# Moving the transposes of the normalised activations from the tensor engine to DMA transposes on the sync queue, and double-buffering the gate PSUM bank

A Trainium2 kernel in raw Bass for eight cores, reviewed for correctness before it was run.

## The reference

~~~python
import numpy as np
import jax
import jax.numpy as jnp
def _softmax(x, axis=-1):
    return jax.nn.softmax(x, axis=axis)
def _gelu(x):
    return jax.nn.gelu(x, approximate=True)
def _silu(x):
    return jax.nn.silu(x)
def _sigmoid(x):
    return jax.nn.sigmoid(x)
def _layernorm(x, axis=-1, eps=1e-5):
    m = jnp.mean(x, axis=axis, keepdims=True)
    v = jnp.var(x, axis=axis, keepdims=True)
    return (x - m) / jnp.sqrt(v + eps)
def _scatter_add(tgt, idx, src, axis=0):
    return tgt.at[idx].add(src)
def _segment_sum(src, seg, n):
    return jax.ops.segment_sum(src, seg, n)
kernel_name = 'mk_seq_postln_d1_jaxref_1024_255f34'
def setup_inputs(seed: int = 0):
    np.random.seed(seed)
    _w = jnp.asarray
    def _L0_attn_setup():
        import jax, jax.numpy as jnp
        import numpy as np
        D_MODEL = 1024
        N_HEADS = 16
        D_HEAD = D_MODEL // N_HEADS
        BLOCK = 128
        B, T = (2, 2048)
        def _flash_attention(Q, K, V, block_size, scale):
            Bb, H, Tt, d = Q.shape
            n_blocks = Tt // block_size
            Kb = K.reshape(Bb, H, n_blocks, block_size, d).transpose(2, 0, 1, 3, 4)
            Vb = V.reshape(Bb, H, n_blocks, block_size, d).transpose(2, 0, 1, 3, 4)
            starts = jnp.arange(n_blocks) * block_size
            q_pos = jnp.arange(Tt)
            def step(carry, xs):
                m, l, acc = carry
                kb, vb, st = xs
                scores = scale * jnp.einsum('bhtd,bhsd->bhts', Q, kb)
                kv_pos = st + jnp.arange(block_size)
                future = kv_pos[None, :] > q_pos[:, None]
                scores = jnp.where(future[None, None], -jnp.inf, scores)
                m_new = jnp.maximum(m, jnp.max(scores, axis=-1, keepdims=True))
                p = jnp.exp(scores - m_new)
                corr = jnp.exp(m - m_new)
                l = corr * l + jnp.sum(p, axis=-1, keepdims=True)
                acc = corr * acc + jnp.einsum('bhts,bhsd->bhtd', p, vb)
                return ((m_new, l, acc), None)
            m0 = jnp.full((Bb, H, Tt, 1), -jnp.inf, dtype=jnp.float32)
            l0 = jnp.zeros((Bb, H, Tt, 1), dtype=jnp.float32)
            a0 = jnp.zeros((Bb, H, Tt, d), dtype=jnp.float32)
            (m, l, acc), _ = jax.lax.scan(step, (m0, l0, a0), (Kb, Vb, starts))
            return acc / jnp.maximum(l, 1e-12)
        key = jax.random.key(seed)
        ks = jax.random.split(key, 5)
        x = jax.random.normal(ks[0], (B, T, D_MODEL), dtype=jnp.float32)
        def init_w(k):
            return jax.random.normal(k, (D_MODEL, D_MODEL), dtype=jnp.float32) / np.sqrt(D_MODEL).astype(np.float32)
        return {'x': x, 'Wq': init_w(ks[1]), 'Wk': init_w(ks[2]), 'Wv': init_w(ks[3]), 'Wo': init_w(ks[4])}
    _L0_attn_in = _L0_attn_setup()
    def _L0_ffn_setup():
        import jax, jax.numpy as jnp
        import numpy as np
        DIM = 1024
        HIDDEN = 3072
        SCALE = 1.0 / 127.0
        def _dequant(w_int, dtype):
            return w_int.astype(dtype) * jnp.asarray(SCALE, dtype)
        key = jax.random.key(seed)
        k_x, k_g, k_u, k_d = jax.random.split(key, 4)
        x = jax.random.normal(k_x, (4, 2048, DIM), dtype=jnp.float32)
        w_gate = jax.random.randint(k_g, (HIDDEN, DIM), -127, 128, dtype=jnp.int32)
        w_up = jax.random.randint(k_u, (HIDDEN, DIM), -127, 128, dtype=jnp.int32)
        w_down = jax.random.randint(k_d, (DIM, HIDDEN), -127, 128, dtype=jnp.int32)
        return {'x': x, 'w_gate': w_gate, 'w_up': w_up, 'w_down': w_down}
    _L0_ffn_in = _L0_ffn_setup()
    _d = {
        "L0_attn_x": _L0_attn_in["x"],
        "L0_attn_Wq": _L0_attn_in["Wq"],
        "L0_attn_Wk": _L0_attn_in["Wk"],
        "L0_attn_Wv": _L0_attn_in["Wv"],
        "L0_attn_Wo": _L0_attn_in["Wo"],
        "L0_ffn_w_gate": _L0_ffn_in["w_gate"],
        "L0_ffn_w_up": _L0_ffn_in["w_up"],
        "L0_ffn_w_down": _L0_ffn_in["w_down"],
    }
    _x0 = _d["L0_attn_x"]
    _d["L0_attn_x"] = jax.random.normal(jax.random.fold_in(jax.random.key(seed), 1), (4, 4096, 1024), dtype=_x0.dtype)
    del _x0
    return _d
def reference(L0_attn_x, L0_attn_Wq, L0_attn_Wk, L0_attn_Wv, L0_attn_Wo, L0_ffn_w_gate, L0_ffn_w_up, L0_ffn_w_down):
    def _L0_attn_ref(x, Wq, Wk, Wv, Wo):
        import jax, jax.numpy as jnp
        import numpy as np
        D_MODEL = 1024
        N_HEADS = 16
        D_HEAD = D_MODEL // N_HEADS
        BLOCK = 128
        B, T = (2, 2048)
        def _flash_attention(Q, K, V, block_size, scale):
            Bb, H, Tt, d = Q.shape
            n_blocks = Tt // block_size
            Kb = K.reshape(Bb, H, n_blocks, block_size, d).transpose(2, 0, 1, 3, 4)
            Vb = V.reshape(Bb, H, n_blocks, block_size, d).transpose(2, 0, 1, 3, 4)
            starts = jnp.arange(n_blocks) * block_size
            q_pos = jnp.arange(Tt)
            def step(carry, xs):
                m, l, acc = carry
                kb, vb, st = xs
                scores = scale * jnp.einsum('bhtd,bhsd->bhts', Q, kb)
                kv_pos = st + jnp.arange(block_size)
                future = kv_pos[None, :] > q_pos[:, None]
                scores = jnp.where(future[None, None], -jnp.inf, scores)
                m_new = jnp.maximum(m, jnp.max(scores, axis=-1, keepdims=True))
                p = jnp.exp(scores - m_new)
                corr = jnp.exp(m - m_new)
                l = corr * l + jnp.sum(p, axis=-1, keepdims=True)
                acc = corr * acc + jnp.einsum('bhts,bhsd->bhtd', p, vb)
                return ((m_new, l, acc), None)
            m0 = jnp.full((Bb, H, Tt, 1), -jnp.inf, dtype=jnp.float32)
            l0 = jnp.zeros((Bb, H, Tt, 1), dtype=jnp.float32)
            a0 = jnp.zeros((Bb, H, Tt, d), dtype=jnp.float32)
            (m, l, acc), _ = jax.lax.scan(step, (m0, l0, a0), (Kb, Vb, starts))
            return acc / jnp.maximum(l, 1e-12)
        Bx, Tx, _ = x.shape
        scale = 1.0 / np.sqrt(D_HEAD).astype(np.float32)
        def proj(W):
            y = jnp.einsum('btm,nm->btn', x, W)
            return y.reshape(Bx, Tx, N_HEADS, D_HEAD).transpose(0, 2, 1, 3)
        Q, K, V = (proj(Wq), proj(Wk), proj(Wv))
        O = _flash_attention(Q.astype(jnp.float32), K.astype(jnp.float32), V.astype(jnp.float32), BLOCK, scale)
        O = O.astype(x.dtype).transpose(0, 2, 1, 3).reshape(Bx, Tx, D_MODEL)
        return jnp.einsum('btm,nm->btn', O, Wo)
    def _L0_ffn_ref(x, w_gate, w_up, w_down):
        import jax, jax.numpy as jnp
        import numpy as np
        DIM = 1024
        HIDDEN = 3072
        SCALE = 1.0 / 127.0
        def _dequant(w_int, dtype):
            return w_int.astype(dtype) * jnp.asarray(SCALE, dtype)
        wg = _dequant(w_gate, x.dtype)
        wu = _dequant(w_up, x.dtype)
        wd = _dequant(w_down, x.dtype)
        gate = jnp.einsum('bsd,hd->bsh', x, wg)
        up = jnp.einsum('bsd,hd->bsh', x, wu)
        h = jax.nn.silu(gate) * up
        return jnp.einsum('bsh,dh->bsd', h, wd)
    x = L0_attn_x
    x = _layernorm(x + _L0_attn_ref(x, L0_attn_Wq, L0_attn_Wk, L0_attn_Wv, L0_attn_Wo), axis=-1)
    x = _layernorm(x + _L0_ffn_ref(x, L0_ffn_w_gate, L0_ffn_w_up, L0_ffn_w_down), axis=-1)
    return x
~~~

## The kernel before

This version passed the check below.

Parts that the change does not touch are left out, as marked.

~~~python
import numpy as np
import ml_dtypes
from contextlib import ExitStack
import concourse.bass as bass
import concourse.mybir as mybir
from concourse.bass_utils import run_bass_kernel_spmd
F32 = mybir.dt.float32
BF16 = mybir.dt.bfloat16
I32 = mybir.dt.int32
AF = mybir.ActivationFunctionType
AX = mybir.AxisListType
ALU = mybir.AluOpType
SBUF_BASE = 16512
FULL_CFG = dict(D=1024, NH=16, DH=64, HID=3072, T=4096, B=4,
                SCALE=0.125, QSCALE=1.0 / 127.0, EPS=1e-5)
def _own_blocks(cfg, parity):
    return [2 * j + parity for j in range(cfg["T"] // 256)]
def _key_blocks(cfg, parity):
    out = []
    for g in range(cfg["T"] // 1024):
        out += [8 * g + 2 * j + parity for j in range(4)]
        out += [8 * g + 2 * j + 1 - parity for j in range(4)]
# ... lines 23 to 29 left out
class Sem:
    def __init__(self, stack, nc, name):
        self.h = stack.enter_context(nc.semaphore(name))
# ... lines 33 to 51 left out
def build_program(cfg):
    D, NH, HID, T = cfg["D"], cfg["NH"], cfg["HID"], cfg["T"]
    NCH = D // 128
    NHC = HID // 128
    TOWN = T // 2
    NTS = T // 512
    NBANK = TOWN // 512
    NPASS = NH // 2
    NTT = TOWN // 128
    NWB = 4
    NPT = 8
    NOS = 2
    QS = cfg["QSCALE"]
    VW = 4 * 65
    EPS = float(cfg["EPS"])
    nc = bass.Bass("TRN2", target_bir_lowering=False, num_devices=1)
    pe, dve, act, pool, sp_q = nc.tensor, nc.vector, nc.scalar, nc.gpsimd, nc.sync
    xP = nc.dram_tensor("xP", [NTS, 128, NCH * 512], F32, kind="ExternalInput").ap()
    xtok = nc.dram_tensor("xtok", [TOWN, D], F32, kind="ExternalInput").ap()
    wqP = nc.dram_tensor("wqP", [NPASS, 128, NCH * 128], F32, kind="ExternalInput").ap()
    wkP = nc.dram_tensor("wkP", [NPASS, 128, NCH * 128], F32, kind="ExternalInput").ap()
    wvP = nc.dram_tensor("wvP", [NPASS // 2, 128, NCH * 256], F32, kind="ExternalInput").ap()
    woP = nc.dram_tensor("woP", [128, NCH * D], F32, kind="ExternalInput").ap()
    wguP = nc.dram_tensor("wguP", [NHC, 128, 2 * D], I32, kind="ExternalInput").ap()
    wdP = nc.dram_tensor("wdP", [128, NHC * D], I32, kind="ExternalInput").ap()
    maskd = nc.dram_tensor("maskd", [128, 3 * 512], BF16, kind="ExternalInput").ap()
    identd = nc.dram_tensor("identd", [128, 128], BF16, kind="ExternalInput").ap()
    selfd = nc.dram_tensor("selfd", [128, 4], F32, kind="ExternalInput").ap()
    yout = nc.dram_tensor("yout", [TOWN, D], F32, kind="ExternalOutput").ap()
    linvd = nc.dram_tensor("linvd", [NPASS * NBANK, 1024], F32, kind="Internal").ap()
    wgub = nc.dram_tensor("wgub", [NHC, 128, 2 * D], BF16, kind="Internal").ap()
    wdb = nc.dram_tensor("wdb", [128, NHC * D], BF16, kind="Internal").ap()
    KB = 1024
    st = ExitStack()
    with st:
        def region(offset):
# ... lines 88 to 101 left out
        at_a = region(A0)
        x1 = [at_a(f"x1_{t}", [128, D], F32) for t in range(NTT)]
        at_b = region(B0)
        ofm = at_b("ofm", [128, NCH * TOWN], BF16)
# ... lines 106 to 116 left out
        at_c = region(C0)
        ybf = [at_c(f"ybf{i}", [128, D], BF16) for i in range(3)]
        sgb = [at_c(f"sgb{i}", [128, 512], BF16) for i in range(2)]
        at_c = region(C0 + 24 * KB)
        x1T = [at_c(f"x1T{i}", [128, NCH * 512], BF16) for i in range(2)]
        at_c = region(C0 + 8 * KB)
        x1T += [at_c(f"x1T{i}", [128, NCH * 512], BF16) for i in range(2, 4)]
        at_c = region(C0 + 41 * KB)
        wgu = [at_c(f"wgu{i}", [128, 2 * D], BF16) for i in range(NWB)]
        at_d = region(D0)
        pt = [at_d(f"pt{i}", [128, 1024], BF16) for i in range(NPT)]
# ... lines 128 to 133 left out
        mk = at_f("mk", [128, 3 * 512], BF16)
        ident = at_f("ident", [128, 128], BF16)
        onesb = at_f("onesb", [128, 32], BF16)
        onesf = at_f("onesf", [128, 128], F32)
# ... lines 138 to 145 left out
        st6 = [at_f(f"st6_{i}", [128, 12], F32) for i in range(2)]
        mv = [at_f(f"mv{t}", [128, 8], F32) for t in range(NTT)]
        s_pe = Sem(st, nc, "s_pe")
        s_dve = Sem(st, nc, "s_dve")
        s_act = Sem(st, nc, "s_act")
        s_pool = Sem(st, nc, "s_pool")
        s_ini = Sem(st, nc, "s_ini")
        s_xb = [Sem(st, nc, f"s_xb{i}") for i in range(NTS)]
        s_wk = [Sem(st, nc, f"s_wk{i}") for i in range(2)]
        s_wq = [Sem(st, nc, f"s_wq{i}") for i in range(2)]
        s_wv = [Sem(st, nc, f"s_wv{i}") for i in range(2)]
        s_lc = [Sem(st, nc, f"s_lc{i}") for i in range(4)]
        s_lw = [Sem(st, nc, f"s_lw{i}") for i in range(4)]
        s_lb = [Sem(st, nc, "s_lb0")]
        s_wo = Sem(st, nc, "s_wo")
        s_x1 = [Sem(st, nc, f"s_x1{i}") for i in range(4)]
        s_wg = [Sem(st, nc, f"s_wg{i}") for i in range(NWB)]
        s_wd = [Sem(st, nc, f"s_wd{i}") for i in range(6)]
        s_out = Sem(st, nc, "s_out")
        s_cv = Sem(st, nc, "s_cv")
        dve.memset(onesb[:, :], 1.0)
        dve.memset(onesf[:, :], 1.0)
        dve.memset(epsc[:, :], EPS)
        for i in range(2):
            ones_at = vbuf[i][:, :].rearrange("p (k c) -> p k c", c=65)[:, :, 64:65]
            s_dve.inc(dve.memset(ones_at, 1.0))
        preset = s_dve.n
        preload_table_set(nc, "natural_log_exp_and_others")
        wk_at, wq_at, wv_at = {}, {}, {}
        def load_wk(p):
            wk_at[p] = s_wk[p % 2].inc(pool.dma_start(wkb[p % 2][:, :], wkP[p]), 16)
        def load_wq(p):
            wq_at[p] = s_wq[p % 2].inc(pool.dma_start(wqb[p % 2][:, :], wqP[p]), 16)
        def load_wv(v):
            wv_at[v] = s_wv[v % 2].inc(pool.dma_start(wvb[v % 2][:, :], wvP[v]), 16)
        def load_x(ts):
# ... lines 182 to 190 left out
        load_wv(1)
        wait(sp_q, s_xb[NTS - 1], 16)
        s_ini.inc(sp_q.dma_start(self4[:, :], selfd), 16)
        s_ini.inc(sp_q.dma_start(mk[:, :], maskd), 16)
        s_ini.inc(sp_q.dma_start(ident[:, :], identd), 16)
        att_ps = ExitStack()
        sps = [att_ps.enter_context(nc.psum_tensor(f"sps{i}", [128, 1024], F32))
               for i in range(2)]
        ops = att_ps.enter_context(nc.psum_tensor("ops", [65, 1024], F32))
        pp = [att_ps.enter_context(nc.psum_tensor(f"pp{i}", [128, 512], F32))
              for i in range(2)]
        PIECE, LAST, WAITS = 1, 2, 3
        pp_free = [0, 0]
        pp_turn = [0]
        opened = [None]
        midway = [False]
        def next_pp():
            if opened[0] is not None:
                return 1 - opened[0]["bank"]
            pp_turn[0] += 1
# ... lines 211 to 213 left out
        def k_group(p, ts):
            i = next_pp()
            wait(pe, s_dve, pp_free[i])
            wait(pe, s_wk[p % 2], wk_at[p])
            wait(pe, s_xb[ts], 16)
            for c in range(NCH):
                mm = pe.matmul(pp[i][:, :], wkb[p % 2][:, c * 128:(c + 1) * 128],
                               xb[ts][:, c * 512:(c + 1) * 512],
                               start=(c == 0), stop=(c == NCH - 1))
                if c < NCH - 1:
                    yield 1.0
            s_pe.inc(mm)
            wait(dve, s_pe, s_pe.n)
            s_dve.inc(dve.tensor_copy(kbuf[p % 2][:, ts * 512:(ts + 1) * 512], pp[i][:, :]))
            pp_free[i] = s_dve.n
            k_ready[p] = s_dve.n
            yield 1.0
        def q_group(p, g):
            i = next_pp()
            wait(pe, s_dve, pp_free[i])
            wait(pe, s_wq[p % 2], wq_at[p])
            wait(pe, s_xb[2 * g], 16)
            for c in range(NCH):
                mm = pe.matmul(pp[i][:, :], wqb[p % 2][:, c * 128:(c + 1) * 128],
                               xb[2 * g][:, c * 512:(c + 1) * 512],
                               start=(c == 0), stop=(c == NCH - 1))
                if c < NCH - 1:
                    yield 1.0
            s_pe.inc(mm)
            wait(dve, s_pe, s_pe.n)
            s_dve.inc(dve.tensor_scalar_mul(qbuf[p % 2][:, g * 512:(g + 1) * 512],
                                            pp[i][:, :], cfg["SCALE"]))
            pp_free[i] = s_dve.n
            q_ready[p] = s_dve.n
            yield 1.0
        def v_group(v, ts, half):
            i = next_pp()
            wait(pe, s_dve, pp_free[i])
            wait(pe, s_wv[v % 2], wv_at[v])
            wait(pe, s_xb[ts], 16)
            for b in range(2):
                t0 = (2 * half + b) * 128
                for c in range(NCH):
                    mm = pe.matmul(pp[i][:, b * 256:(b + 1) * 256],
                                   xb[ts][:, c * 512 + t0:c * 512 + t0 + 128],
                                   wvb[v % 2][:, c * 256:(c + 1) * 256],
                                   start=(c == 0), stop=(c == NCH - 1))
                    if b == 0 or c < NCH - 1:
                        yield 0.52
            s_pe.inc(mm)
            wait(dve, s_pe, s_pe.n)
            kb = ts * 4 + half * 2
            dst = vbuf[v % 2][:, kb * VW:(kb + 2) * VW].rearrange(
                "p (k c) -> p k c", c=65)[:, :, 0:64]
            src = pp[i][:, :].rearrange("p (k c) -> p k c", c=64)
            s_dve.inc(dve.tensor_copy(dst, src))
            pp_free[i] = s_dve.n
            v_ready[v] = s_dve.n
            yield 0.52
        def turn_on(new):
# ... lines 274 to 280 left out
            if new is not None:
                wait(pe, s_dve, pp_free[new["bank"]])
            for c in range(NCH):
                for group, r in ((new, slice(0, 64)), (old, slice(64, 128))):
# ... lines 285 to 304 left out
        def k_begin(p, ts):
# ... lines 306 to 312 left out
            return turn_on(dict(mms=mms, finish=finish,
                                waits=[(s_wk[p % 2], wk_at[p])] if ts == 0 else []))
        def q_begin(p, g):
            def finish(bank):
# ... lines 317 to 322 left out
            return turn_on(dict(mms=mms, finish=finish,
                                waits=[(s_wq[p % 2], wq_at[p])] if g == 0 else []))
        def v_begin(v, ts, half):
            def finish(bank):
# ... lines 327 to 337 left out
            return turn_on(dict(mms=mms, finish=finish,
                                waits=[(s_wv[v % 2], wv_at[v])] if half == 0 else []))
        sq_free = [0]
        sq_at = [0, 0]
# ... lines 342 to 353 left out
        def norms(p, part, slices=(0, 1, 2, 3)):
            i = next_pp()
            wait(pe, s_dve, max(pp_free[i], sq_at[0], preset))
            for j in range(4):
                mm = pe.matmul(pp[i][32 * j:32 * j + 32, :], onesb[:, :],
# ... lines 359 to 375 left out
        def gather_max(p):
            i = next_pp()
            wait(pe, s_dve, max(pp_free[i], sq_at[1]))
            e8_free[0] = s_pe.inc(pe.matmul(pp[i][:, 0:8], onesf[:, :], e8[:, :],
                                            start=True, stop=True))
# ... lines 381 to 386 left out
        def roots(p):
            wait(act, s_dve, sq_at[1])
            s_act.inc(act.activation(kq[:, 2:4], kq[:, 0:2], AF.Ln))
            wait(act, s_act, s_act.n)
            act_c[0] = s_act.inc(act.activation(kq[:, 0:2], kq[:, 2:4], AF.Exp, scale=0.5))
            wait(dve, s_act, s_act.n)
# ... lines 393 to 415 left out
        VALUES = [7, 7, 8, 7, 7, 8, 4]
# ... lines 417 to 541 left out
        def scores(j):
# ... lines 543 to 557 left out
            s_pe.inc(mm)
            wait(act, s_pe, s_pe.n)
            if s["opens"]:
                wait(act, s_dve, c_ready[p])
            if s["late"] and s["first"]:
                wait(act, s_dve, c_ready["all"])
            exp_at[j] = s_act.inc(act.activation(pt[j % NPT][:, :], buf[:, :], AF.Exp,
                                                 bias=cbias[(p + s["late"]) % 2][:, 0:1]))
            pt_at[j] = (s_act, s_act.n)
        def masks(j):
# ... lines 568 to 576 left out
            if stride == 1:
                tv = t.rearrange("p (h q) -> p h q", h=2)[:, :, 0:128]
                mv_ = m[:, 0:256].rearrange("p (h q) -> p h q", h=2)
            else:
                tv = t.rearrange("p (h b q) -> p h b q", h=2, q=128)[:, :, 0:4:stride // 128, :]
                mv_ = m.rearrange("p (h b q) -> p h b q", h=2, q=128)
            s_dve.inc(dve.tensor_mul(tv, tv, mv_))
            pt_at[j] = (s_dve, s_dve.n)
        def values(j, half_turn, turn_of_heads):
# ... lines 586 to 588 left out
            if half_turn == 0:
# ... lines 590 to 592 left out
                if s["opens"] or s["mask"]:
                    while v_done.get(p // 2, 0) < 4 * (s["g"] + 1):
                        next(work)
                    if v_seen.get(p // 2, 0) < v_ready[p // 2]:
                        v_seen[p // 2] = v_ready[p // 2]
                        wait(pe, s_dve, v_ready[p // 2])
            for kb, q0, w, so in s["segs"]:
                for half in range(2):
                    h = half ^ turn_of_heads
                    r = slice(64 * half, 64 * half + 64)
                    c0 = kb * VW + (2 * (p % 2) + h) * 65
                    mm = pe.matmul(ops[:, h * 512 + q0:h * 512 + q0 + w],
                                   vt[r, c0:c0 + 65],
                                   pt[j % NPT][r, h * 512 + so:h * 512 + so + w],
                                   start=(s["first"] and half_turn == 0),
                                   stop=(s["last"] and half_turn == 1),
                                   skip_group_check=True)
            pv_at[j] = s_pe.inc(mm)
        ostg_free = [0] * NOS
        lb_free = [0]
        def unit_out(u, j):
# ... lines 614 to 617 left out
            i = u % 4
            wait(sp_q, s_dve, s_dve.n)
            s_lc[i].inc(sp_q.dma_start(lcol[i][:, :], o[64:65, :]), 16)
        def unit_recip(u):
            i = u % 4
            wait(dve, s_lc[i], s_lc[i].n)
            wait(dve, s_lw[i], s_lw[i].n)
            s_dve.inc(dve.reciprocal(rcol[i][:, :], lcol[i][:, :]))
            wait(sp_q, s_dve, s_dve.n)
            s_lw[i].inc(sp_q.dma_start(
                linvd[u:u + 1, :].rearrange("o (p f) -> (o p) f", f=8), rcol[i][:, :]), 16)
            wait(sp_q, s_lw[i], s_lw[i].n)
            k = 0
            wait(sp_q, s_pool, lb_free[k])
            s_lb[k].inc(sp_q.dma_start(
                lb[k][:, :], linvd[u:u + 1, :].partition_broadcast(64)), 16)
        def unit_scale(u):
# ... lines 635 to 645 left out
        def unit_ready(u):
            wo_ready[u] = scaled[u]
        def moments(t, h, ready):
            xv = x1[t][:, h * 512:(h + 1) * 512]
            wait(dve, s_dve, ready)
            s_dve.inc(dve.bn_stats(st6[t % 2][:, 6 * h:6 * h + 6], xv))
        def mean_var(t):
            m = mv[t]
            wait(dve, s_dve, s_dve.n)
            s_dve.inc(dve.bn_aggr(m[:, 0:2], st6[t % 2][:, :]))
            wait(dve, s_dve, s_dve.n)
            return s_dve.inc(dve.tensor_scalar_mul(m[:, 4:5], m[:, 0:1], -1.0))
        ybf_free = [0] * 3
        ybf_at, x1T_at, ln_ready = {}, {}, {}
        early_next = [0]
        turned = [0]
        over = [False]
        def rstd_early(t):
            m = mv[t]
            wait(act, s_dve, ln_ready[t])
            s_act.inc(act.activation(m[:, 5:6], m[:, 1:2], AF.Ln, bias=epsc[:, 0:1]))
            wait(act, s_act, s_act.n)
            ln_ready[t] = s_act.inc(act.activation(m[:, 2:3], m[:, 5:6], AF.Exp, scale=-0.5))
        def ybf_early(t):
            m = mv[t]
            wait(dve, s_act, ln_ready[t])
            s_dve.inc(dve.tensor_mul(m[:, 3:4], m[:, 4:5], m[:, 2:3]))
            wait(dve, s_dve, s_dve.n)
            wait(dve, s_pe, ybf_free[t % 3])
            n = s_dve.inc(dve.tensor_scalar(ybf[t % 3][:, :], x1[t][:, :], m[:, 2:3], m[:, 3:4],
                                            ALU.mult, ALU.add))
            ybf_at[t] = (s_dve, n)
        def early_half(t, h):
            g = t // 4
            def finish(bank):
                if h == 0:
                    wait(dve, s_x1[g], 64)
                xv = x1[t][:, h * 512:(h + 1) * 512]
                free = s_dve.inc(dve.tensor_add(xv, bank[:, :], xv))
                moments(t, h, free)
                if h == 1:
                    ln_ready[t] = mean_var(t)
                    pending.append((tick[0] + 3, lambda: rstd_early(t)))
                    pending.append((tick[0] + 5, lambda: ybf_early(t)))
                    pending.sort(key=lambda e: e[0])
                return free
            waits = []
            if t % 4 == 0 and h == 0:
                waits = [(s_pool, max(wo_ready[p * NBANK + g] for p in range(NPASS))),
                         (s_wo, s_wo.n)]
            mms = [(slice(0, 512), ofm[:, kc * TOWN + t * 128:kc * TOWN + t * 128 + 128],
                    wob[:, kc * D + h * 512:kc * D + h * 512 + 512]) for kc in range(NCH)]
            return turn_on(dict(mms=mms, finish=finish, waits=waits))
        def early_turn(t):
            g, k = t // 4, t % 4
            i = next_pp()
            wait(pe, ybf_at[t][0], ybf_at[t][1])
            wait(pe, s_dve, pp_free[i])
            tp = pp[i][:, :].bitcast(BF16)
            for c in range(NCH):
                mm = pe.transpose(tp[:, c * 128:(c + 1) * 128],
                                  ybf[t % 3][:, c * 128:(c + 1) * 128], ident[:, :])
            ybf_free[t % 3] = s_pe.inc(mm)
            wait(dve, s_pe, s_pe.n)
            dst = x1T[g][:, :].rearrange("p (c q) -> p c q", c=NCH)[:, :, k * 128:(k + 1) * 128]
            n = s_dve.inc(dve.tensor_copy(dst, tp.rearrange("p (c q) -> p c q", c=NCH)))
            x1T_at[g] = (s_dve, n)
            pp_free[i] = n
            yield LAST
        def early_tiles():
            while early_next[0] < 8 and not over[0]:
                t = early_next[0]
                if (NPASS - 1) * NBANK + t // 4 not in wo_ready:
                    yield WAITS
                    continue
                early_next[0] += 1
                yield from early_half(t, 0)
                yield from early_half(t, 1)
                while turned[0] <= t - 2 and not over[0]:
                    if turned[0] in ybf_at:
                        turned[0] += 1
                        yield from early_turn(turned[0] - 1)
                    else:
                        yield WAITS
            yield from turn_on(None)
        def settle(now):
            while pending and pending[0][0] <= now:
                pending.pop(0)[1]()
        def look_ahead(j):
            if j >= NJ:
                return
            while plan[j]["p"] not in c_ready:
                next(work)
            while plan[j]["late"] and "all" not in c_ready:
                next(work)
            scores(j)
        def finished(j):
            done = plan[j]
            if done["last"]:
                u = done["unit"]
                unit_out(u, j)
                late = (6, 13) if done["g"] == NBANK - 1 else (8, 20)
                pending.append((tick[0] + late[0], lambda u=u: unit_recip(u)))
                pending.append((tick[0] + late[0], lambda u=u: unit_scale(u)))
                pending.append((tick[0] + late[1], lambda u=u: unit_ready(u)))
                pending.sort(key=lambda e: e[0])
            if done["p"] < NPASS - 1 and j % 13 == 12:
                convert_piece()
            n = j - (NJ - 136)
            if 0 <= n < 32 and n % 8 == 2:
                wait(pool, s_pe, s_pe.n)
                wo_load(2 + n // 8)
        NJ = len(plan)
        periods = []
        for first in (j for j in range(NJ) if plan[j]["first"]):
# ... lines 761 to 763 left out
            for n in range(parts):
                size = -(-left // (parts - n))
                periods.append(list(range(j, j + size)))
                j += size
                left -= size
        periods += [[], []]
        LIGHT = [(19, 20), (19, 20), (), (19, 20), (19, 20), (),
# ... lines 771 to 776 left out
        for n, now in enumerate(periods):
            heads = n % 2
            tick[0] = now[-1] if now else NJ
            new_bank = bool(fresh) and plan[fresh[0]]["first"] and fresh[0] > 0
            if begun:
                wait(pe, s_pe, pv_at[begun[-1]])
            pieces_now = 2
            if now and n % 24 in LIGHT[plan[now[0]]["p"]]:
                pieces_now = 1
            def seconds(steps):
# ... lines 787 to 796 left out
            if new_bank:
                seconds(begun)
                following(now[:1])
                settle(tick[0])
                more = fill(1)
                following(now[1:2])
                if more and pieces_now > 1:
                    fill(1)
                firsts(fresh)
                following(now[2:])
            else:
                seconds(begun[:2])
                following(now[:1])
# ... lines 810 to 812 left out
                firsts(fresh[2:])
                settle(tick[0])
                more = fill(1)
                bank_next = bool(now) and plan[now[0]]["first"]
                if not bank_next:
                    following(now[1:][-1:])
                if more and pieces_now > 1:
                    fill(1)
                if bank_next:
                    following(now[1:][-1:])
            begun, fresh = fresh, now
        over[0] = True
        for _ in work:
            pass
        settle(NJ + 5)
        att_pe = s_pe.n
        att_act = exp_at[NJ - 1]
        att_dve = s_dve.n
        att_ps.close()
        dps = [[st.enter_context(nc.psum_tensor(f"dps{i}_{h}", [128, 512], F32))
                for h in range(2)] for i in range(2)]
        ups = [st.enter_context(nc.psum_tensor(f"ups{i}", [128, 512], F32)) for i in range(2)]
        gps = st.enter_context(nc.psum_tensor("gps", [128, 512], F32))
        tps = st.enter_context(nc.psum_tensor("tps", [128, 1024], BF16))
        dps_free = [[(s_act, att_act)] * 2, [(s_act, att_act)] * 2]
        tps_free = [(s_dve, att_dve)]
        def rstd_shift(t, ready):
            m = mv[t]
            wait(act, s_dve, ready)
            s_act.inc(act.activation(m[:, 5:6], m[:, 1:2], AF.Ln, bias=epsc[:, 0:1]))
            wait(act, s_act, s_act.n)
            s_act.inc(act.activation(m[:, 2:3], m[:, 5:6], AF.Exp, scale=-0.5))
            wait(act, s_act, s_act.n)
            s_act.inc(act.activation(m[:, 3:4], m[:, 4:5], AF.Identity, scale=m[:, 2:3]))
            wait(act, s_act, s_act.n)
        def out_proj(t):
            g, i = t // 4, t % 2
            if t % 4 == 0:
                wait(pe, s_pool, max(wo_ready[p * NBANK + g] for p in range(NPASS)))
                if t == 0:
                    wait(pe, s_wo, s_wo.n)
            for h in range(2):
                wait(pe, dps_free[i][h][0], dps_free[i][h][1])
                for kc in range(NCH):
                    mm = pe.matmul(dps[i][h][:, :],
                                   ofm[:, kc * TOWN + t * 128:kc * TOWN + t * 128 + 128],
                                   wob[:, kc * D + h * 512:kc * D + h * 512 + 512],
                                   start=(kc == 0), stop=(kc == NCH - 1))
                s_pe.inc(mm)
                wait(dve, s_pe, s_pe.n)
                if h == 0:
                    wait(dve, s_x1[t // 4], s_x1[t // 4].n)
                xv = x1[t][:, h * 512:(h + 1) * 512]
                s_dve.inc(dve.tensor_add(xv, dps[i][h][:, :], xv))
                dps_free[i][h] = (s_dve, s_dve.n)
                moments(t, h, s_dve.n)
            ln_ready[t] = mean_var(t)
        def normalised(t):
            rstd_shift(t, ln_ready[t])
            wait(act, s_pe, ybf_free[t % 3])
            n = s_act.inc(act.activation(ybf[t % 3][:, :], x1[t][:, :], AF.Identity,
                                         bias=mv[t][:, 3:4], scale=mv[t][:, 2:3]))
            ybf_at[t] = (s_act, n)
        def turn(t):
            g, k = t // 4, t % 4
            wait(pe, ybf_at[t][0], ybf_at[t][1])
            wait(pe, tps_free[0][0], tps_free[0][1])
            for c in range(NCH):
                mm = pe.transpose(tps[:, c * 128:(c + 1) * 128],
                                  ybf[t % 3][:, c * 128:(c + 1) * 128], ident[:, :])
            ybf_free[t % 3] = s_pe.inc(mm)
            wait(act, s_pe, s_pe.n)
            dst = x1T[g][:, :].rearrange("p (c q) -> p c q", c=NCH)[:, :, k * 128:(k + 1) * 128]
            src = tps[:, :].rearrange("p (c q) -> p c q", c=NCH)
            x1T_at[g] = (s_act, s_act.inc(act.copy(dst, src)))
            tps_free[0] = (s_act, s_act.n)
        wgu_free = [att_pe] * NWB
        wgu_at = {}
        wgu_next = [0]
        def load_wgu():
            n = wgu_next[0]
            if n >= NBANK * NHC:
                return
            i = n % NWB
            wait(pool, s_pe, wgu_free[i])
            wgu_at[n] = s_wg[i].inc(pool.dma_start(wgu[i][:, :], wgub[n % NHC]), 16)
            wgu_next[0] += 1
        wd_next = [0]
        def load_wd():
            n = wd_next[0]
            if n < 6:
                s_wd[n].inc(pool.dma_start(wd[:, n * 4 * D:(n + 1) * 4 * D],
                                           wdb[:, n * 4 * D:(n + 1) * 4 * D]), 16)
                wd_next[0] += 1
        wait(pool, s_cv, s_cv.n)
        for _ in range(NWB):
            load_wgu()
        settle(NJ + 100)
        for t in range(early_next[0], NTT):
            out_proj(t)
            while turned[0] <= t - 2:
                turn(turned[0])
                turned[0] += 1
            if t < NTT - 1:
                normalised(t)
            else:
                rstd_early(t)
                ybf_early(t)
        wo_done = s_pe.n
        wait(pool, s_pe, wo_done)
        gps_free = [0]
        ups_free = [0, 0]
        sgb_free = [0, 0]
        h_at = {}
        h_free = [0]
        def gate_up(g):
            xt = x1T[g]
            wait(pe, x1T_at[g][0], x1T_at[g][1])
            for hc in range(NHC):
                n = g * NHC + hc
                i = n % NWB
                j = hc % 2
                wait(pe, s_wg[i], wgu_at[n])
                if n == 0:
                    wait(pe, s_dve, max(pp_free))
                wait(pe, s_dve, ups_free[j])
                for c in range(NCH):
                    mm = pe.matmul(ups[j][:, :], wgu[i][:, D + c * 128:D + (c + 1) * 128],
                                   xt[:, c * 512:(c + 1) * 512],
                                   start=(c == 0), stop=(c == NCH - 1))
                s_pe.inc(mm)
                wait(pe, s_act, gps_free[0])
                for c in range(NCH):
                    mm = pe.matmul(gps[:, :], wgu[i][:, c * 128:(c + 1) * 128],
                                   xt[:, c * 512:(c + 1) * 512],
                                   start=(c == 0), stop=(c == NCH - 1))
                g_done = wgu_free[i] = s_pe.inc(mm)
                wait(act, s_pe, g_done)
                wait(act, s_dve, sgb_free[j])
                gps_free[0] = s_act.inc(act.activation(sgb[j][:, :], gps[:, :], AF.Silu, scale=QS))
                wait(dve, s_pe, max(wgu_free[i], h_free[0]))
                wait(dve, s_act, s_act.n)
                h_at[hc] = s_dve.inc(dve.scalar_tensor_tensor(
                    hbuf[:, hc * 512:(hc + 1) * 512], ups[j][:, :], QS * QS, sgb[j][:, :],
                    op0=ALU.mult, op1=ALU.mult))
                ups_free[j] = s_dve.n
                sgb_free[j] = s_dve.n
                load_wgu()
                if hc % 2 == 0:
                    load_wd()
        ln2_ready = {}
        def finish_tile(t):
            rstd_shift(t, ln2_ready[t])
            if t == NTT - 1:
                both = s_act.n
                s_act.inc(act.activation(x1[t][:, 0:512], x1[t][:, 0:512], AF.Identity,
                                         bias=mv[t][:, 3:4], scale=mv[t][:, 2:3]))
                wait(sp_q, s_act, s_act.n)
                s_out.inc(sp_q.dma_start(yout[t * 128:(t + 1) * 128, 0:512],
                                         x1[t][:, 0:512]), 16)
                wait(dve, s_act, both)
                s_dve.inc(dve.tensor_scalar(x1[t][:, 512:D], x1[t][:, 512:D], mv[t][:, 2:3],
                                            mv[t][:, 3:4], ALU.mult, ALU.add))
                wait(sp_q, s_dve, s_dve.n)
                s_out.inc(sp_q.dma_start(yout[t * 128:(t + 1) * 128, 512:D],
                                         x1[t][:, 512:D]), 16)
                return
            s_act.inc(act.activation(x1[t][:, :], x1[t][:, :], AF.Identity,
                                     bias=mv[t][:, 3:4], scale=mv[t][:, 2:3]))
            wait(sp_q, s_act, s_act.n)
            s_out.inc(sp_q.dma_start(yout[t * 128:(t + 1) * 128, :], x1[t][:, :]), 16)
        def down(g):
            preload_table_set(nc, "natural_log_exp_and_others")
            for k in range(4):
                t = 4 * g + k
                i = t % 2
                for h in range(2):
                    wait(pe, dps_free[i][h][0], dps_free[i][h][1])
                    for hc in range(NHC):
                        if k == 0 and h == 0:
                            wait(pe, s_dve, h_at[hc])
                            if g == 0 and hc % 4 == 0:
                                wait(pe, s_wd[hc // 4], 16)
                        mm = pe.matmul(dps[i][h][:, :],
                                       hbuf[:, hc * 512 + k * 128:hc * 512 + k * 128 + 128],
                                       wd[:, hc * D + h * 512:hc * D + h * 512 + 512],
                                       start=(hc == 0), stop=(hc == NHC - 1))
                    s_pe.inc(mm)
                    wait(dve, s_pe, s_pe.n)
                    xv = x1[t][:, h * 512:(h + 1) * 512]
                    wait(dve, ybf_at[t][0], ybf_at[t][1])
                    s_dve.inc(dve.scalar_tensor_tensor(xv, xv, mv[t][:, 2:3], dps[i][h][:, :],
                                                       op0=ALU.mult, op1=ALU.add))
                    dps_free[i][h] = (s_dve, s_dve.n)
                    moments(t, h, s_dve.n)
                ln2_ready[t] = mean_var(t)
                if g > 0:
                    finish_tile(t - 4)
                if g == NBANK - 1:
                    finish_tile(t)
            h_free[0] = s_pe.n
        for g in range(NBANK):
            preload_table_set(nc, "silu_and_others")
            gate_up(g)
            while turned[0] < NTT:
                turn(turned[0])
                turned[0] += 1
            down(g)
        wait(sp_q, s_out, s_out.n)
    return nc
def make_core_inputs(cfg, x, wq, wk, wv, wo, wg, wu, wd):
    bf = ml_dtypes.bfloat16
    tril = np.triu(np.ones((128, 128), np.float32))
    D, HID, T = cfg["D"], cfg["HID"], cfg["T"]
    nch, nhc, npass = D // 128, HID // 128, cfg["NH"] // 2
    def rows_by_chunk(w, cols):
        n = w.shape[0] // cols
        return np.ascontiguousarray(
            w.T.reshape(nch, 128, n, cols).transpose(2, 1, 0, 3)).reshape(n, 128, nch * cols)
    wqP = rows_by_chunk(wq, 128)
    wkP = rows_by_chunk(wk, 128)
    wvP = rows_by_chunk(wv, 256)
# ... lines 1035 to 1045 left out
    for c in range(2 * cfg["B"]):
# ... lines 1047 to 1054 left out
        maskv = np.concatenate([tril] * 4 + [other] * 4 + [tril, other] * 2, axis=1).astype(bf)
        in_maps.append(dict(
            xP=xP, xtok=np.ascontiguousarray(x[b][cols]), wqP=wqP, wkP=wkP, wvP=wvP,
            woP=woP, wguP=wguP, wdP=wdP, maskd=maskv, identd=identv, selfd=selfv))
    return in_maps
def assemble_output(cfg, results):
    T, D, B = cfg["T"], cfg["D"], cfg["B"]
# ... lines 1062 to 1081 left out
~~~

## The change

The change takes the 128x128 transposes that build `x1T` off the tensor engine and issues them as eight DMA transposes per token tile on the sync queue, counted by a new semaphore `s_tr`. This removes the PSUM round trip and the evacuation copies on the vector and scalar engines. The `turned` bookkeeping goes away because each tile is queued for transposition as soon as its `ybf` is due. The bank that held `tps` becomes a second gate accumulator, so the gate matmuls of one hidden chunk no longer wait for the Silu of the chunk before.

~~~diff
--- before.py
+++ after.py
@@ -162,8 +162,9 @@
         s_wg = [Sem(st, nc, f"s_wg{i}") for i in range(NWB)]
         s_wd = [Sem(st, nc, f"s_wd{i}") for i in range(6)]
         s_out = Sem(st, nc, "s_out")
         s_cv = Sem(st, nc, "s_cv")
+        s_tr = Sem(st, nc, "s_tr")
         dve.memset(onesb[:, :], 1.0)
         dve.memset(onesf[:, :], 1.0)
         dve.memset(epsc[:, :], EPS)
         for i in range(2):
@@ -657,9 +658,8 @@
             return s_dve.inc(dve.tensor_scalar_mul(m[:, 4:5], m[:, 0:1], -1.0))
         ybf_free = [0] * 3
         ybf_at, x1T_at, ln_ready = {}, {}, {}
         early_next = [0]
-        turned = [0]
         over = [False]
         def rstd_early(t):
             m = mv[t]
             wait(act, s_dve, ln_ready[t])
@@ -670,9 +670,9 @@
             m = mv[t]
             wait(dve, s_act, ln_ready[t])
             s_dve.inc(dve.tensor_mul(m[:, 3:4], m[:, 4:5], m[:, 2:3]))
             wait(dve, s_dve, s_dve.n)
-            wait(dve, s_pe, ybf_free[t % 3])
+            wait(dve, s_tr, ybf_free[t % 3])
             n = s_dve.inc(dve.tensor_scalar(ybf[t % 3][:, :], x1[t][:, :], m[:, 2:3], m[:, 3:4],
                                             ALU.mult, ALU.add))
             ybf_at[t] = (s_dve, n)
         def early_half(t, h):
@@ -686,8 +686,9 @@
                 if h == 1:
                     ln_ready[t] = mean_var(t)
                     pending.append((tick[0] + 3, lambda: rstd_early(t)))
                     pending.append((tick[0] + 5, lambda: ybf_early(t)))
+                    pending.append((tick[0] + 6, lambda n=s_pe.n: turn(t, n)))
                     pending.sort(key=lambda e: e[0])
                 return free
             waits = []
             if t % 4 == 0 and h == 0:
@@ -695,24 +696,18 @@
                          (s_wo, s_wo.n)]
             mms = [(slice(0, 512), ofm[:, kc * TOWN + t * 128:kc * TOWN + t * 128 + 128],
                     wob[:, kc * D + h * 512:kc * D + h * 512 + 512]) for kc in range(NCH)]
             return turn_on(dict(mms=mms, finish=finish, waits=waits))
-        def early_turn(t):
+        def turn(t, ready):
             g, k = t // 4, t % 4
-            i = next_pp()
-            wait(pe, ybf_at[t][0], ybf_at[t][1])
-            wait(pe, s_dve, pp_free[i])
-            tp = pp[i][:, :].bitcast(BF16)
+            wait(sp_q, ybf_at[t][0], ybf_at[t][1])
+            wait(sp_q, s_pe, ready)
             for c in range(NCH):
-                mm = pe.transpose(tp[:, c * 128:(c + 1) * 128],
-                                  ybf[t % 3][:, c * 128:(c + 1) * 128], ident[:, :])
-            ybf_free[t % 3] = s_pe.inc(mm)
-            wait(dve, s_pe, s_pe.n)
-            dst = x1T[g][:, :].rearrange("p (c q) -> p c q", c=NCH)[:, :, k * 128:(k + 1) * 128]
-            n = s_dve.inc(dve.tensor_copy(dst, tp.rearrange("p (c q) -> p c q", c=NCH)))
-            x1T_at[g] = (s_dve, n)
-            pp_free[i] = n
-            yield LAST
+                s_tr.inc(sp_q.dma_start_transpose(
+                    x1T[g][:, c * 512 + k * 128:c * 512 + k * 128 + 128],
+                    ybf[t % 3][:, c * 128:(c + 1) * 128]), 16)
+            ybf_free[t % 3] = s_tr.n
+            x1T_at[g] = s_tr.n
         def early_tiles():
             while early_next[0] < 8 and not over[0]:
                 t = early_next[0]
                 if (NPASS - 1) * NBANK + t // 4 not in wo_ready:
@@ -720,14 +715,8 @@
                     continue
                 early_next[0] += 1
                 yield from early_half(t, 0)
                 yield from early_half(t, 1)
-                while turned[0] <= t - 2 and not over[0]:
-                    if turned[0] in ybf_at:
-                        turned[0] += 1
-                        yield from early_turn(turned[0] - 1)
-                    else:
-                        yield WAITS
             yield from turn_on(None)
         def settle(now):
             while pending and pending[0][0] <= now:
                 pending.pop(0)[1]()
@@ -826,17 +815,14 @@
             pass
         settle(NJ + 5)
         att_pe = s_pe.n
         att_act = exp_at[NJ - 1]
-        att_dve = s_dve.n
         att_ps.close()
         dps = [[st.enter_context(nc.psum_tensor(f"dps{i}_{h}", [128, 512], F32))
                 for h in range(2)] for i in range(2)]
         ups = [st.enter_context(nc.psum_tensor(f"ups{i}", [128, 512], F32)) for i in range(2)]
-        gps = st.enter_context(nc.psum_tensor("gps", [128, 512], F32))
-        tps = st.enter_context(nc.psum_tensor("tps", [128, 1024], BF16))
+        gps = [st.enter_context(nc.psum_tensor(f"gps{i}", [128, 512], F32)) for i in range(2)]
         dps_free = [[(s_act, att_act)] * 2, [(s_act, att_act)] * 2]
-        tps_free = [(s_dve, att_dve)]
         def rstd_shift(t, ready):
             m = mv[t]
             wait(act, s_dve, ready)
             s_act.inc(act.activation(m[:, 5:6], m[:, 1:2], AF.Ln, bias=epsc[:, 0:1]))
@@ -868,25 +854,12 @@
                 moments(t, h, s_dve.n)
             ln_ready[t] = mean_var(t)
         def normalised(t):
             rstd_shift(t, ln_ready[t])
-            wait(act, s_pe, ybf_free[t % 3])
+            wait(act, s_tr, ybf_free[t % 3])
             n = s_act.inc(act.activation(ybf[t % 3][:, :], x1[t][:, :], AF.Identity,
                                          bias=mv[t][:, 3:4], scale=mv[t][:, 2:3]))
             ybf_at[t] = (s_act, n)
-        def turn(t):
-            g, k = t // 4, t % 4
-            wait(pe, ybf_at[t][0], ybf_at[t][1])
-            wait(pe, tps_free[0][0], tps_free[0][1])
-            for c in range(NCH):
-                mm = pe.transpose(tps[:, c * 128:(c + 1) * 128],
-                                  ybf[t % 3][:, c * 128:(c + 1) * 128], ident[:, :])
-            ybf_free[t % 3] = s_pe.inc(mm)
-            wait(act, s_pe, s_pe.n)
-            dst = x1T[g][:, :].rearrange("p (c q) -> p c q", c=NCH)[:, :, k * 128:(k + 1) * 128]
-            src = tps[:, :].rearrange("p (c q) -> p c q", c=NCH)
-            x1T_at[g] = (s_act, s_act.inc(act.copy(dst, src)))
-            tps_free[0] = (s_act, s_act.n)
         wgu_free = [att_pe] * NWB
         wgu_at = {}
         wgu_next = [0]
         def load_wgu():
@@ -909,26 +882,24 @@
             load_wgu()
         settle(NJ + 100)
         for t in range(early_next[0], NTT):
             out_proj(t)
-            while turned[0] <= t - 2:
-                turn(turned[0])
-                turned[0] += 1
             if t < NTT - 1:
                 normalised(t)
             else:
                 rstd_early(t)
                 ybf_early(t)
+            turn(t, att_pe)
         wo_done = s_pe.n
         wait(pool, s_pe, wo_done)
-        gps_free = [0]
+        gps_free = [0, 0]
         ups_free = [0, 0]
         sgb_free = [0, 0]
         h_at = {}
         h_free = [0]
         def gate_up(g):
             xt = x1T[g]
-            wait(pe, x1T_at[g][0], x1T_at[g][1])
+            wait(pe, s_tr, x1T_at[g])
             for hc in range(NHC):
                 n = g * NHC + hc
                 i = n % NWB
                 j = hc % 2
@@ -940,17 +911,17 @@
                     mm = pe.matmul(ups[j][:, :], wgu[i][:, D + c * 128:D + (c + 1) * 128],
                                    xt[:, c * 512:(c + 1) * 512],
                                    start=(c == 0), stop=(c == NCH - 1))
                 s_pe.inc(mm)
-                wait(pe, s_act, gps_free[0])
+                wait(pe, s_act, gps_free[j])
                 for c in range(NCH):
-                    mm = pe.matmul(gps[:, :], wgu[i][:, c * 128:(c + 1) * 128],
+                    mm = pe.matmul(gps[j][:, :], wgu[i][:, c * 128:(c + 1) * 128],
                                    xt[:, c * 512:(c + 1) * 512],
                                    start=(c == 0), stop=(c == NCH - 1))
                 g_done = wgu_free[i] = s_pe.inc(mm)
                 wait(act, s_pe, g_done)
                 wait(act, s_dve, sgb_free[j])
-                gps_free[0] = s_act.inc(act.activation(sgb[j][:, :], gps[:, :], AF.Silu, scale=QS))
+                gps_free[j] = s_act.inc(act.activation(sgb[j][:, :], gps[j][:, :], AF.Silu, scale=QS))
                 wait(dve, s_pe, max(wgu_free[i], h_free[0]))
                 wait(dve, s_act, s_act.n)
                 h_at[hc] = s_dve.inc(dve.scalar_tensor_tensor(
                     hbuf[:, hc * 512:(hc + 1) * 512], ups[j][:, :], QS * QS, sgb[j][:, :],
@@ -1013,11 +984,8 @@
             h_free[0] = s_pe.n
         for g in range(NBANK):
             preload_table_set(nc, "silu_and_others")
             gate_up(g)
-            while turned[0] < NTT:
-                turn(turned[0])
-                turned[0] += 1
             down(g)
         wait(sp_q, s_out, s_out.n)
     return nc
 def make_core_inputs(cfg, x, wq, wk, wv, wo, wg, wu, wd):
~~~

## The check

The check is the build for the chip, then a run in the instruction-level simulator with its race detector on. The run must end, and the outputs must be finite and agree with the reference within bounds. The ways it can end:

A. it passes
B. a data race: two accesses to the same memory (SBUF, PSUM or DRAM) that nothing orders, a PSUM bank conflict among them
C. a semaphore race: a wait that different increments can meet, or an increment or clear that is not ordered with a wait and can change what the wait sees
D. deadlock or hang: instructions wait on each other for ever, whether the build finds the cycle, the simulator stops, or the run times out
E. NaN or inf turns up in an output or on the way
F. wrong values: finite, but they differ from the reference by more than the check allows
G. a read of memory that was never written or still holds another tile's data, or an access out of bounds
H. the build refuses the kernel: no space, an operand or instruction that the hardware rules do not allow, or a check of the builder such as low-precision accumulation
I. the chip stops the program with an error

## The review, before the run

**PSUM banks.** The new layout is `dps` 4 + `ups` 2 + `gps` 2 = 8 banks, so it fits. If allocation follows declaration order, `gps[0]` and `gps[1]` take the banks of `pp[0]` and `pp[1]`. `wait(pe, s_dve, max(pp_free))` at `n == 0` covers both. Dropping `att_dve` looks safe. From its third tile on, `out_proj` waits on `dps_free` values that come from DVE adds issued after the last attention evacuation. `gps_free[j]`, `sgb_free[j]` and `ups_free[j]` use the same index `j = hc % 2`. Safe.

**x1T destinations.** Early tiles write only `x1T[0]` and `x1T[1]`. `turn` waits for `ybf_at[t]` and for `ready`, which is `s_pe.n` captured after that tile's projection, so earlier PE readers of the overlaid bytes are done. Late tiles wait for `att_pe`. Safe as far as the shown layout tells.

**DMA transpose operands.** They are bf16, 128x128, SBUF destination, issued from SP, at byte offsets that are multiples of 256. All transposes share one issuing queue, so two transposing streams never overlap. The blocks land at `c*512 + k*128`, the layout that `gate_up` reads. Safe.

**Deadlock.** Every wait names a count already emitted: `rstd_early` is due at +3, `ybf_early` at +5 and `turn` at +6. `turn(t-3)` comes before `ybf_early(t)` unless four tiles finish in one tick, which the fill rate makes unlikely. No cycle found.

**ybf write after read, and `s_tr`.** This is the doubtful place. Each tile adds 8 × 16 = 128 to the single semaphore `s_tr`.
- `turn(0)` ends at 128, `turn(1)` at 256, `turn(2)` at 384.
- `ybf_early(3)` reuses `ybf[0]` after `wait(dve, s_tr, ybf_free[t % 3])`, that is `s_tr >= 128`.
- On the sync queue, `turn(1)` waits only for `ybf_at[1]` and a PE count. `turn(2)` does likewise. Neither waits for the transposes of tile 0.

All 24 transposes can therefore be in flight when DVE tests for 128, if nothing else holds the sync queue back between them. The count can be reached with, say, 112 from tile 0 and 16 from tile 1. DVE would then overwrite `ybf[0]` while a transpose still reads it. Among the waits in `turn`, the first that depends on tile 0's transposes is that of `turn(3)`, through `ybf_at[3]`, which is too late.

The DMA page of the Trainium skill says that DMAs from one queue need not finish in order. It adds that two in flight on one semaphore can let an intermediate wait pass early. The old code had no such exposure, because `ybf_free` was a PE count and PE completes in order.

The same fault recurs in two places. `normalised` waits for tile t-3 while t-2 and t-1 may be in flight. `wait(pe, s_tr, x1T_at[g])` in `gate_up(1)` asks for 1024 while later tiles push the total towards 2048. PE could then read `x1T[1]` columns that have not landed.

The rest of the kernel avoids this pattern. It has one semaphore per `xb` slice (`s_xb`), one per `wd` piece (`s_wd`) and one per `wgu` slot. `s_x1[g]` is waited only at its full 64. `s_out` is waited only at its final total. `s_tr` is the only visible DMA semaphore waited at an intermediate count with later increments unordered.

**Numerics.** The transposes move bf16 unchanged, so values would match if the ordering held.

Least trust: `s_tr` as one counter for all tiles. A detector may report the consequent overwrite of `ybf` as a data race instead, but the ambiguous wait comes first.

A 0.13, B 0.08, C 0.70, D 0.02, E 0.01, F 0.01, G 0.01, H 0.04, I 0.00

Forecast: C

## The result

The version failed with a semaphore race.

~~~text
SemaphoreRace: DVE (I-11944) waits for semaphore $145 s_tr >= 128, which can be met by SP (I-11532) (incremented it to 16), SP (I-11533) (incremented it to 32), SP (I-11534) (incremented it to 48), SP (I-11535) (incremented it to 64), SP (I-11536) (incremented it to 80), SP (I-11537) (incremented it to 96), SP (I-11538) (incremented it to 112), SP (I-11539) (incremented it to 128) and also by SP (I-11676) (incremented it to 144), SP (I-11677) (incremented it to 160), SP (I-11678) (incremented it to 176), SP (I-11679) (incremented it to 192), SP (I-11680) (incremented it to 208), SP (I-11681) (incremented it to 224), SP (I-11682) (incremented it to 240), SP (I-11683) (incremented it to 256): on hardware the wait may pass after either.
~~~

## The repair

A later version passed the same check. Against the failing version:

~~~diff
--- before.py
+++ after.py
@@ -157,19 +157,19 @@
         s_lc = [Sem(st, nc, f"s_lc{i}") for i in range(4)]
         s_lw = [Sem(st, nc, f"s_lw{i}") for i in range(4)]
         s_lb = [Sem(st, nc, "s_lb0")]
         s_wo = Sem(st, nc, "s_wo")
         s_x1 = [Sem(st, nc, f"s_x1{i}") for i in range(4)]
         s_wg = [Sem(st, nc, f"s_wg{i}") for i in range(NWB)]
         s_wd = [Sem(st, nc, f"s_wd{i}") for i in range(6)]
         s_out = Sem(st, nc, "s_out")
         s_cv = Sem(st, nc, "s_cv")
-        s_tr = Sem(st, nc, "s_tr")
+        s_tr = [Sem(st, nc, f"s_tr{i}") for i in range(3)]
         dve.memset(onesb[:, :], 1.0)
         dve.memset(onesf[:, :], 1.0)
         dve.memset(epsc[:, :], EPS)
         for i in range(2):
             ones_at = vbuf[i][:, :].rearrange("p (k c) -> p k c", c=65)[:, :, 64:65]
             s_dve.inc(dve.memset(ones_at, 1.0))
         preset = s_dve.n
         preload_table_set(nc, "natural_log_exp_and_others")
         wk_at, wq_at, wv_at = {}, {}, {}
@@ -665,19 +665,19 @@
             wait(act, s_dve, ln_ready[t])
             s_act.inc(act.activation(m[:, 5:6], m[:, 1:2], AF.Ln, bias=epsc[:, 0:1]))
             wait(act, s_act, s_act.n)
             ln_ready[t] = s_act.inc(act.activation(m[:, 2:3], m[:, 5:6], AF.Exp, scale=-0.5))
         def ybf_early(t):
             m = mv[t]
             wait(dve, s_act, ln_ready[t])
             s_dve.inc(dve.tensor_mul(m[:, 3:4], m[:, 4:5], m[:, 2:3]))
             wait(dve, s_dve, s_dve.n)
-            wait(dve, s_tr, ybf_free[t % 3])
+            wait(dve, s_tr[t % 3], ybf_free[t % 3])
             n = s_dve.inc(dve.tensor_scalar(ybf[t % 3][:, :], x1[t][:, :], m[:, 2:3], m[:, 3:4],
                                             ALU.mult, ALU.add))
             ybf_at[t] = (s_dve, n)
         def early_half(t, h):
             g = t // 4
             def finish(bank):
                 if h == 0:
                     wait(dve, s_x1[g], 64)
                 xv = x1[t][:, h * 512:(h + 1) * 512]
@@ -696,23 +696,23 @@
                          (s_wo, s_wo.n)]
             mms = [(slice(0, 512), ofm[:, kc * TOWN + t * 128:kc * TOWN + t * 128 + 128],
                     wob[:, kc * D + h * 512:kc * D + h * 512 + 512]) for kc in range(NCH)]
             return turn_on(dict(mms=mms, finish=finish, waits=waits))
         def turn(t, ready):
             g, k = t // 4, t % 4
             wait(sp_q, ybf_at[t][0], ybf_at[t][1])
             wait(sp_q, s_pe, ready)
             for c in range(NCH):
-                s_tr.inc(sp_q.dma_start_transpose(
+                s_tr[t % 3].inc(sp_q.dma_start_transpose(
                     x1T[g][:, c * 512 + k * 128:c * 512 + k * 128 + 128],
                     ybf[t % 3][:, c * 128:(c + 1) * 128]), 16)
-            ybf_free[t % 3] = s_tr.n
-            x1T_at[g] = s_tr.n
+            ybf_free[t % 3] = s_tr[t % 3].n
+            x1T_at.setdefault(g, []).append((s_tr[t % 3], s_tr[t % 3].n))
         def early_tiles():
             while early_next[0] < 8 and not over[0]:
                 t = early_next[0]
                 if (NPASS - 1) * NBANK + t // 4 not in wo_ready:
                     yield WAITS
                     continue
                 early_next[0] += 1
                 yield from early_half(t, 0)
                 yield from early_half(t, 1)
@@ -849,19 +849,19 @@
                 if h == 0:
                     wait(dve, s_x1[t // 4], s_x1[t // 4].n)
                 xv = x1[t][:, h * 512:(h + 1) * 512]
                 s_dve.inc(dve.tensor_add(xv, dps[i][h][:, :], xv))
                 dps_free[i][h] = (s_dve, s_dve.n)
                 moments(t, h, s_dve.n)
             ln_ready[t] = mean_var(t)
         def normalised(t):
             rstd_shift(t, ln_ready[t])
-            wait(act, s_tr, ybf_free[t % 3])
+            wait(act, s_tr[t % 3], ybf_free[t % 3])
             n = s_act.inc(act.activation(ybf[t % 3][:, :], x1[t][:, :], AF.Identity,
                                          bias=mv[t][:, 3:4], scale=mv[t][:, 2:3]))
             ybf_at[t] = (s_act, n)
         wgu_free = [att_pe] * NWB
         wgu_at = {}
         wgu_next = [0]
         def load_wgu():
             n = wgu_next[0]
             if n >= NBANK * NHC:
@@ -892,19 +892,20 @@
         wo_done = s_pe.n
         wait(pool, s_pe, wo_done)
         gps_free = [0, 0]
         ups_free = [0, 0]
         sgb_free = [0, 0]
         h_at = {}
         h_free = [0]
         def gate_up(g):
             xt = x1T[g]
-            wait(pe, s_tr, x1T_at[g])
+            for sem, value in x1T_at[g]:
+                wait(pe, sem, value)
             for hc in range(NHC):
                 n = g * NHC + hc
                 i = n % NWB
                 j = hc % 2
                 wait(pe, s_wg[i], wgu_at[n])
                 if n == 0:
                     wait(pe, s_dve, max(pp_free))
                 wait(pe, s_dve, ups_free[j])
                 for c in range(NCH):
~~~

## Why

**The fault.** The change counts every DMA transpose of every token tile on one semaphore, `s_tr`. In `turn`, the call `s_tr.inc(sp_q.dma_start_transpose(` runs NCH = 8 times with an increment of 16, so each tile adds 128. With tiles queued in order, tile 0 covers 16 to 128 and tile 1 covers 144 to 256. Those are exactly the two lists in the message: eight SP instructions up to 128, then eight up to 256.

The waiter is DVE, which waits on `s_tr` only in `ybf_early`, through `wait(dve, s_tr, ybf_free[t % 3])`. `ybf_free` starts at 0, and `ybf_free[0]` is 128 only between `turn(0)` and `turn(3)`. So the wait for 128 belongs to tile 3, which is about to overwrite `ybf[0]`.

For that wait to mean "tile 0 has been read", tile 1's increments would have to come after tile 0's last one. Nothing enforces this. Before tile 1's transposes `turn` makes the sync queue wait only for `ybf_at[1]` and a PE count, and neither depends on tile 0's transposes finishing. The page "DMA: Bandwidth & Descriptors" of the Trainium skill states that DMAs from one issuing engine need not complete in order. The count can therefore reach 128 as 112 from tile 0 plus 16 from tile 1, while one transpose still reads `ybf[0]`.

**The repair.** `s_tr = [Sem(st, nc, f"s_tr{i}") for i in range(3)]` gives each `ybf` slot its own semaphore. `turn` increments `s_tr[t % 3]`, and `ybf_early` and `normalised` wait on the same one. Tile 3 now waits for `s_tr[0] >= 128`, and only tile 0 has raised it by then. The next tile on that semaphore is tile 3 itself. Its transposes sit behind `ybf_at[3]`, which is produced after that wait. Each later round of a slot repeats the argument.

This cures the fault rather than silencing the check, because at most one tile's increments are in flight per semaphore and each wait is for its full total.

The change in `gate_up` follows from the split. A single final count no longer covers four tiles spread over three semaphores, so `x1T_at` becomes a list and PE waits for each entry. For group 0 these are `s_tr[0]` at 128, `s_tr[1]` at 128, `s_tr[2]` at 128 and `s_tr[0]` at 256. The last is unambiguous too, since tile 6's increments come only after its `ybf` write has waited for 256.

All lines of the repair serve this purpose. The doubled `gps` bank, the removal of `tps` and `att_dve`, and the transposes themselves stay as they were, and the later version passes with them.

**Not settled.** The run stopped at the first report. Whether the ACT wait in `normalised` or the PE wait `wait(pe, s_tr, x1T_at[g])` would also have been reported is not run, though by the code they share the weakness (the PE wait for groups 1 and 2, not for the last, whose count is the final total). The message also does not say why tile 2's increments are absent from its list.

## On a chip

Yes, it could do harm: DVE could overwrite a `ybf` slot while an unfinished transpose still reads it, and PE could read `x1T` columns that have not landed, giving wrong numbers without an error. This rests on the page "DMA: Bandwidth & Descriptors" of the Trainium skill, which reports stale data on trn2 when two DMAs in flight shared one semaphore, and on the code. No chip run of this kernel is shown, and how often the window would be hit is unknown.

## The review in hindsight

The review was right in letter and place. The deciding step was to ask what holds the sync queue back between tiles: "On the sync queue, `turn(1)` waits only for `ybf_at[1]` and a PE count." Together with 8 × 16 = 128 per tile, that gave the very wait in the message, DVE on `s_tr` at 128, and the mixture of 112 and 16 that can meet it. Comparing `s_tr` with the per-slot semaphores elsewhere in the kernel pointed at the form the repair took.

One statement does not name the waits that `unit_recip` puts on the sync queue, and is neither confirmed nor refuted by the run. The review says "All 24 transposes can therefore be in flight when DVE tests for 128, if nothing else holds the sync queue back between them." The message lists only sixteen increments, those up to 256. The argument needs only tiles 0 and 1, so nothing depends on the larger figure.

The two further places it named, `normalised` and `gate_up`, do not appear in the failing run's message. The repair changes both of their waits, but their failing on their own is not run.

## What to carry to other kernels

When work moves from an in-order engine to DMA, recheck every wait that relied on that engine's completion order: one running count no longer says which transfer has finished. For each DMA semaphore waited at an intermediate value, find what stops later transfers from raising it before that value is reached. With a semaphore per buffer slot, check that the next transfer on that slot is itself ordered behind a wait for the full count of the one before, and that a consumer of several slots waits on each of their semaphores.
